# A change to a kernel

A Trainium2 kernel in raw Bass. Each change is traced through the code before it is run; then its result is given, and at the end why.

## The inputs

From the reference program:

~~~python
kernel_name = 'mk_cond_resid_d1_seqx_r2_babfcd'
_drawn_inputs = setup_inputs
def setup_inputs(seed: int=0):
    np.random.seed(seed)
    _w = jnp.asarray
    def _rec_inputs():
        import jax
        import jax.numpy as jnp
        _rk = jax.random.key(seed)
        x = 4.136e-05 + 0.9999 * jax.random.normal(jax.random.fold_in(_rk, 1), (128, 128, 512), jnp.float32)
        _lenS = 128 - jax.random.randint(jax.random.fold_in(_rk, 7), (128,), 0, max(1, 128 // 4) + 1, jnp.int32)
        _lenS2 = 128 - jax.random.randint(jax.random.fold_in(_rk, 8), (128,), 0, max(1, 128 // 4) + 1, jnp.int32)
        cond_1024 = -0.00499425 + 1.0058 * jax.random.normal(jax.random.fold_in(_rk, 11), (128, 512), jnp.float32)
        return (x, cond_1024)
    x, cond_1024 = _rec_inputs()
    def _L0_cond_setup():
        import jax, jax.numpy as jnp
        import numpy as np
        B, N, D, C = (32, 128, 512, 512)
        key = jax.random.key(seed)
        k1, k2, k3, k4 = jax.random.split(key, 4)
        scale = 1.0 / np.sqrt(D)
        return {'encoded_utterance': jax.random.normal(k1, (B, D), dtype=jnp.float32), 'element_embeddings': jax.random.normal(k2, (B, N, D), dtype=jnp.float32), 'weight_matrix': jax.random.normal(k3, (2 * D, C), dtype=jnp.float32) * scale, 'W_proj': jax.random.normal(k4, (D, D), dtype=jnp.float32) * scale, 'b_proj': jnp.zeros((D,), dtype=jnp.float32)}
    _L0_cond_all = _L0_cond_setup()
    _L0_cond_in = {k: v for k, v in _L0_cond_all.items() if k in ('weight_matrix', 'W_proj', 'b_proj')}
    del _L0_cond_all
    return {'x': x, 'cond_1024': cond_1024, 'L0_cond_weight_matrix': _L0_cond_in['weight_matrix'], 'L0_cond_W_proj': _L0_cond_in['W_proj'], 'L0_cond_b_proj': _L0_cond_in['b_proj']}
def setup_inputs(seed=0):
    import zlib
    import numpy as np
    out = dict(_drawn_inputs(seed))
    spreads = {'L0_cond_b_proj': (0.0, 0.1)}
    factors = {}
    for name, (base, spread) in spreads.items():
        noise = np.random.default_rng([zlib.crc32(name.encode()), seed]).standard_normal(out[name].shape)
        drawn = base * np.exp(spread * noise) if base else spread * noise
        out[name] = jnp.asarray(drawn.astype(out[name].dtype))
    for name, factor in factors.items():
        out[name] = (out[name] * factor).astype(out[name].dtype)
    return out
~~~

## The kernel

This version passes the check below. Parts that the changes do not touch are left out, as marked.

~~~python
from contextlib import ExitStack
import concourse.bass as bass
from concourse import mybir
F32 = mybir.dt.float32
F32R = mybir.dt.float32r
BF16 = mybir.dt.bfloat16
ALU = mybir.AluOpType
ACT = mybir.ActivationFunctionType
P = 128
# ... lines 10 to 18 stand in the diff
def build_cond_residual(nc, x, cond, weight_matrix, w_proj, b_proj, out):
    B, N, D = x.shape
    C = weight_matrix.shape[1]
    assert B == P and D == C == 4 * P
    NJ = D // P
    NM = B // Q
    T = TILES_PER_CHUNK
    H = C // 2
    TILE = NM * P
# ... lines 28 to 34 stand in the diff
    b_proj_dram = b_proj.rearrange("(p j) -> p j", j=NJ)
    x_dram = x.rearrange("(i m) n (q w) -> q i m n w", m=NM, q=NQ)
    with ExitStack() as ctx:
        def sb(name, shape, dt=F32):
            return ctx.enter_context(nc.sbuf_tensor(name, shape, dt))
        def sem(name):
            return ctx.enter_context(nc.semaphore(name))
        head_raw = sb("head_raw", [P, HEAD * TILE])
        quad_raw = [sb(f"quad_raw{s}", [P, QUAD * TILE]) for s in range(2)]
        work = [sb(f"work{s}", [P, 6 * S]) for s in range(2)]
        hi = [sb(f"hi{s}", [P, 7 * S], F32R) for s in range(2)]
        lo = [sb(f"lo{s}", [P, 7 * S], F32R) for s in range(2)]
        y = [sb(f"y{s}", [P, QUAD, C]) for s in range(2)]
        snap_rows = [sb(f"snap_rows{s}", [P, T * H]) for s in range(4)]
        snap2 = [rows[:, :].rearrange("p (t c) -> p t c", t=T) for rows in snap_rows[0:2]]
        snap5 = [rows[:, :].rearrange("p (t c) -> p t c", t=T) for rows in snap_rows[2:4]]
        w_e = sb("w_e", [P, NJ, C])
        w_hi = sb("w_hi", [P, NJ, C], F32R)
        w_lo = sb("w_lo", [P, NJ, C], F32R)
        t_hi = sb("t_hi", [P, 4, T, H], F32R)
        t_lo = sb("t_lo", [P, 4, T, H], F32R)
        w_proj_sb = sb("w_proj_sb", [P, NJ, C])
        w_u = sb("w_u", [P, NJ, C])
        b_proj_sb = sb("b_proj_sb", [P, NJ])
        cond_sb = sb("cond_sb", [B, D])
# ... lines 60 to 78 stand in the diff
        bias_psum = banks[3][:, 0, :]
        UP, A22, S1, S2, S3, S4 = 0, 2, 3, 4, 5, 6
        W_A22, W_S3, W_S2, W_S4 = 2, 3, 4, 5
        def slot(buf, at, count=1):
            return buf[:, at * S:(at + count) * S].rearrange("p (r b) -> p r b", b=P)
        a_up = [slot(work[s], 0, 2) for s in range(2)]
        a11 = [slot(work[s], 0) for s in range(2)]
        a12 = [slot(work[s], 1) for s in range(2)]
        a22 = [slot(work[s], W_A22) for s in range(2)]
        s3 = [slot(work[s], W_S3) for s in range(2)]
        s2 = [slot(work[s], W_S2) for s in range(2)]
# ... lines 90 to 112 stand in the diff
        ident_zeroed = sem("ident_zeroed")
        ident_ready = sem("ident_ready")
        cond_flipped = sem("cond_flipped")
        cond_ready = sem("cond_ready")
# ... lines 117 to 121 left out
        bias_copied = sem("bias_copied")
        bias_ready = sem("bias_ready")
        w_diag_ready = sem("w_diag_ready")
        w_hi_ready = [sem(f"w_hi_ready{j}") for j in range(NJ)]
        w_lo_ready = [sem(f"w_lo_ready{j}") for j in range(NJ)]
# ... lines 127 to 136 stand in the diff
        a21_turned = sem("a21_turned")
        a22_turned = sem("a22_turned")
        s1_ready = sem("s1_ready")
        s2_ready = sem("s2_ready")
        s3_ready = sem("s3_ready")
        s4_ready = sem("s4_ready")
        up_hi = sem("up_hi")
        a22_hi = sem("a22_hi")
        s1_hi = sem("s1_hi")
        s2_hi = sem("s2_hi")
# ... lines 147 to 151 left out
        s2_lo = sem("s2_lo")
# ... lines 153 to 162 left out
        b_seeded = sem("b_seeded")
        c_seeded = sem("c_seeded")
        snap2_taken = sem("snap2_taken")
        snap5_taken = sem("snap5_taken")
        c11_out = sem("c11_out")
        c12_out = sem("c12_out")
        c21_out = sem("c21_out")
        c22_out = sem("c22_out")
        b_end_seeded = sem("b_end_seeded")
        m2_end_done = sem("m2_end_done")
        c11_end_out = sem("c11_end_out")
        stored = [sem(f"stored{s}") for s in range(2)]
        last_stored = sem("last_stored")
        block = ctx.enter_context(nc.Block())
# ... lines 177 to 192 stand in the diff
                                 x_dram[q, :, :, bass.ds(HEAD + k * QUAD, QUAD), :]).then_inc(quad_loaded[p], 16)
            def load_direct(c):
                sp.dma_start(direct[:, c * T:(c + 1) * T, :],
                             x[:, c * T:(c + 1) * T, :]).then_inc(direct_loaded[c], 16)
            def load_w_e(n):
                sp.dma_start(w_e[:, 2 * n:2 * n + 2, :], w_e_dram[:, 2 * n:2 * n + 2, :]).then_inc(w_e_loaded[n], 16)
            sp.dma_start(cond_sb[:, :], cond).then_inc(cond_loaded, 16)
            for n in range(2):
                sp.dma_start(w_proj_sb[:, 2 * n:2 * n + 2, :],
                             w_proj_dram[:, 2 * n:2 * n + 2, :]).then_inc(w_proj_loaded[n], 16)
            load_direct(0)
            for n in range(2):
                load_w_e(n)
# ... lines 206 to 221 stand in the diff
                    load_quad(k + 2, p)
                if store:
                    sp.wait_ge(c12_out, k)
                    sp.wait_ge(c11_out, k)
                    sp.wait_ge(c21_out, k)
                    sp.dma_start(out[:, bass.ds(HEAD + (k - 1) * QUAD, QUAD), :],
                                 y[1 - p][:, :, :]).then_inc(stored[1 - p], 16)
            period(1, 1, True, True)
# ... lines 230 to 250 stand in the diff
            pool.memset(ident[:, :], 0.0).then_inc(ident_zeroed, 1)
# ... lines 252 to 282 stand in the diff
                pool.wait_ge(s3_hi, k + 1)
                pool.tensor_tensor(slot(lo[p], S3), s3[p], slot(hi[p], S3).bitcast(F32),
                                   ALU.subtract).then_inc(s3_lo, 1)
# ... lines 286 to 303 stand in the diff
            act.wait_ge(cond_flipped, 1)
            act.copy(cond_t[:, :, :], flip_psum).then_inc(cond_ready, 1)
            act.wait_ge(h_summed, 1)
            act.copy(h[:, :], h_psum).then_inc(h_ready, 1)
            for n in range(T):
                direct_hi(n)
# ... lines 310 to 340 stand in the diff
            def hi_s2(k, p, first):
                part(k, p, first, s2_ready, s2[p], S2, m6_done, s2_hi)
            def hi_a22(k, p, first):
                part(k, p, first, a22_turned, a22[p], A22, m4_done, a22_hi)
            def hi_s4(k, p, first):
                part(k, p, first, s4_ready, s4[p], S4, m3_done, s4_hi)
            def hi_s3(k, p, first):
# ... lines 348 to 361 stand in the diff
                act.copy(c_bank[p], bias_step[:, :].unsqueeze(1).to_broadcast([P, T, H])).then_inc(c_seeded, 1)
            def c21(k, p):
                act.wait_ge(m4_done, k + 1)
                act.copy(y[p][:, lower, left], a_bank[p]).then_inc(c21_out, 1)
# ... lines 366 to 372 stand in the diff
                early = first and p == 0
                if ahead:
                    seed_c(k + 1, 1 - p, early)
                    up(k + 1, 1 - p, early)
                act.wait_ge(m5_done, k + 1)
                if not first:
                    act.wait_ge(c22_out, k - 1)
                act.copy(snap5[p][:, :, :], c_bank[p]).then_inc(snap5_taken, 1)
                if not (first and p == 0):
                    c21(k - 1, 1 - p)
                if ahead:
                    seed_a(k + 1, 1 - p, early)
                    hi_s1(k + 1, 1 - p, early)
                act.wait_ge(m6_done, k + 1)
                if not first:
                    act.wait_ge(c12_out, k - 1)
                act.copy(snap2[p][:, :, :], a_bank[p]).then_inc(snap2_taken, 1)
                if ahead:
                    hi_s2(k + 1, 1 - p, early)
                    hi_a22(k + 1, 1 - p, early)
                    hi_s4(k + 1, 1 - p, early)
                    hi_s3(k + 1, 1 - p, early)
# ... lines 395 to 405 stand in the diff
            period(0, 0, True, True)
            period(1, 1, True, True)
# ... lines 408 to 488 stand in the diff
                dve.wait_ge(snap5_taken, k + 1)
                dve.tensor_tensor(y[p][:, lower, right], a_bank[p], snap5[p][:, :, :], ALU.add).then_inc(c22_out, 1)
            dve.memset(zeros[:, :], 0.0).then_inc(zeros_ready, 1)
            def add_identity(j):
                dve.wait_ge(w_e_loaded[j // 2], 16)
                diag = w_e[:, j, :].rearrange("p (a r) -> p a r", r=NJ)[:, :, j]
                dve.tensor_tensor(diag, diag, ident[:, :], ALU.add).then_inc(w_diag_ready, 1)
            def split_direct(n):
                dve.wait_ge(direct_hi_ready, n + 1)
                dve.tensor_tensor(x_lo[n // T][:, n % T, :, :], direct_psum[n % T],
                                  x_hi[n // T][:, n % T, :, :].bitcast(F32), ALU.subtract).then_inc(direct_lo_ready, 1)
            def split_w(j):
                dve.wait_ge(w_hi_ready[j], 1)
                dve.tensor_tensor(w_lo[:, j, :], w_e[:, j, :], w_hi[:, j, :].bitcast(F32),
                                  ALU.subtract).then_inc(w_lo_ready[j], 1)
            dve.wait_ge(ident_ready, 1)
            add_identity(0)
            dve.wait_ge(w_diag_ready, 1)
            dve.tensor_copy(w_hi[:, 0, :], w_e[:, 0, :]).then_inc(w_hi_ready[0], 1)
            split_direct(0)
            add_identity(1)
            split_direct(1)
            add_identity(2)
# ... lines 512 to 551 stand in the diff
                for _ in range(count):
                    pe.matmul(banks[3][:, 0, :], zeros[:, 0:P], zeros[:, :], start=True, stop=True)
            def flip(psum, cols, done):
                for j in range(NJ):
                    last = pe.transpose(psum[:, j, :], cols[:, j, :], ident[:, :])
                last.then_inc(done, 1)
            def by_j(rows):
# ... lines 559 to 566 left out
            for j in range(NJ):
                pe.wait_ge(w_proj_loaded[j // 2], 16)
                last = pe.matmul(h_psum, cond_t[:, j, :], w_proj_sb[:, j, :], start=(j == 0), stop=(j == NJ - 1))
            last.then_inc(h_summed, 1)
            for t in range(T):
                pe.wait_ge(direct_loaded[0], 16)
# ... lines 573 to 578 left out
            for j in range(NJ + 1):
                if j < NJ:
# ... lines 581 to 585 left out
                    for t in range(T):
                        if j == 0:
                            pe.wait_ge(direct_lo_ready, t + 1)
                        product(t, x_lo[0], w_hi, j)
                if j == NJ - 1:
                    for t in range(T):
                        pe.wait_ge(direct_loaded[1], 16)
                        flip(direct_psum[t], by_j(direct[:, T + t, :]), direct_flipped)
                if j > 0:
                    pe.wait_ge(w_lo_ready[j - 1], 1)
                    for t in range(T):
                        last = product(t, x_hi[0], w_lo, j - 1, last=(j == NJ))
            last.then_inc(multiplied, 1)
            def plain(c):
                for t in range(T):
                    for j in range(NJ):
                        pe.matmul(banks[c][:, t, :], x_hi[c][:, t, j, :], w_hi[:, j, :], start=(j == 0), stop=False)
                        pe.matmul(banks[c][:, t, :], x_hi[c][:, t, j, :], w_lo[:, j, :], start=False, stop=False)
# ... lines 604 to 623 stand in the diff
                    for j in range(T):
                        pe.matmul(psum[:, t, :], a_hi[:, 2 * j + t, :], b_hi[:, j, :], start=False, stop=False,
                                  skip_group_check=True)
                        pe.matmul(psum[:, t, :], a_hi[:, 2 * j + t, :], b_lo[:, j, :], start=False, stop=False,
                                  skip_group_check=True)
                        last = pe.matmul(psum[:, t, :], a_lo[:, 2 * j + t, :], b_hi[:, j, :], start=False,
                                         stop=(j == T - 1), skip_group_check=True)
                return last
            def b_of(w, e, cols):
                return w[:, 2 * e:2 * e + 2, cols]
            def m1(k, p):
                pe.wait_ge(up_lo, k + 1)
                pe.wait_ge(a_seeded, k + 1)
                three_passes(a_bank[p], slot(hi[p], UP), slot(lo[p], UP),
                             b_of(w_hi, 0, left), b_of(w_lo, 0, left)).then_inc(m1_done, 1)
            def m5(k, p):
                pe.wait_ge(s1_lo, k + 1)
                pe.wait_ge(c_seeded, k + 1)
                three_passes(c_bank[p], slot(hi[p], S1), slot(lo[p], S1), t_hi[:, 0], t_lo[:, 0]).then_inc(m5_done, 1)
            def m4(k, p):
                pe.wait_ge(a22_lo, k + 1)
                pe.wait_ge(c22_out, k + 1)
                three_passes(a_bank[p], slot(hi[p], A22), slot(lo[p], A22), t_hi[:, 3], t_lo[:, 3]).then_inc(m4_done, 1)
            def m6(k, p):
                pe.wait_ge(s2_lo, k + 1)
                pe.wait_ge(b_seeded, k + 1)
                three_passes(a_bank[p], slot(hi[p], S2), slot(lo[p], S2), t_hi[:, 1], t_lo[:, 1]).then_inc(m6_done, 1)
            def m2(k, p):
                three_passes(b_bank, slot(hi[p], UP + 1), slot(lo[p], UP + 1),
                             b_of(w_hi, 1, left), b_of(w_lo, 1, left)).then_inc(m2_done, 1)
            def m3(k, p):
                pe.wait_ge(s4_lo, k + 1)
                pe.wait_ge(snap5_taken, k + 1)
                three_passes(c_bank[p], slot(hi[p], S4), slot(lo[p], S4),
                             b_of(w_hi, 1, right), b_of(w_lo, 1, right)).then_inc(m3_done, 1)
            def m7(k, p):
                pe.wait_ge(s3_lo, k + 1)
                pe.wait_ge(snap2_taken, k + 1)
                three_passes(a_bank[p], slot(hi[p], S3), slot(lo[p], S3), t_hi[:, 2], t_lo[:, 2]).then_inc(m7_done, 1)
            def period(k, p, first):
                m1(k, p)
                if first:
                    pe.wait_ge(t_lo_ready, 1)
                m5(k, p)
                if not first:
                    m4(k - 1, 1 - p)
                if first:
                    pe.wait_ge(t_lo_ready, 2)
                m6(k, p)
                m2(k, p)
                m3(k, p)
                if first:
                    pe.wait_ge(t_lo_ready, 3)
                m7(k, p)
            period(0, 0, True)
            pe.wait_ge(t_lo_ready, 4)
            period(1, 1, False)
# ... lines 681 to 700 stand in the diff
    import numpy as np
    import concourse.bacc as bacc
    from concourse.bass_utils import run_bass_kernel_spmd
    nc = bacc.Bacc("TRN2", target_bir_lowering=False, num_devices=1)
# ... lines 705 to 713 left out
~~~

## The check

Each version is built for the chip and then run in the instruction-level simulator with its race detector on. The run must end, and the outputs must be finite and agree with the reference within bounds. A version can fail by a data race, a semaphore race, a deadlock, NaN or inf, wrong values, a read of memory that it has not written, or a refusal by the build. The simulator fills memory that was never written with NaN and refuses most reads of bytes that still belong to an earlier tile.

## Change 1, to the kernel above

~~~diff
--- before.py
+++ after.py
@@ -10,9 +10,8 @@
 Q = 32
 NQ = P // Q
 TILES_PER_CHUNK = 2
-HEAD_CHUNKS = 4
+HEAD_CHUNKS = 2
 QUAD = 4
-DIRECT = 2
 WARM_UP = 6
 WARM_ON = 3
 WARM_LATE = 2
@@ -28,7 +27,7 @@
     S = QUAD * P
     HEAD = HEAD_CHUNKS * T
     QUADS = (N - HEAD) // QUAD
-    assert T == 2 and HEAD == 2 * QUAD and HEAD + QUADS * QUAD == N and QUADS % 2 == 0
+    assert T == 2 and HEAD == QUAD and HEAD + QUADS * QUAD == N and QUADS % 2 == 1
     w_u_dram = weight_matrix[0:D, :].rearrange("(p j) c -> p j c", j=NJ)
     w_e_dram = weight_matrix[D:2 * D, :].rearrange("(p j) c -> p j c", j=NJ)
     w_proj_dram = w_proj.rearrange("(p j) c -> p j c", j=NJ)
@@ -60,19 +59,18 @@
         cond_t = sb("cond_t", [P, NJ, B])
         u_t = sb("u_t", [P, NJ, B])
         bias = sb("bias", [P, C])
+        t_sum = sb("t_sum", [P, 4, T, H])
         bias_step = sb("bias_step", [P, H])
         ident = sb("ident", [P, P])
         zeros = sb("zeros", [P, C], BF16)
         scratch = sb("scratch", [P, 1])
         banks = [ctx.enter_context(nc.psum_tensor(f"banks{s}", [P, T, C], F32)) for s in range(4)]
         def of_chunk(bufs, c):
-            return bufs[c // 2][:, c % 2 * T * S:(c % 2 + 1) * T * S].rearrange("p (t j b) -> p t j b", t=T, j=NJ)
-        x_t = [of_chunk(work, c) for c in range(HEAD_CHUNKS)]
+            return bufs[1][:, c * T * S:(c + 1) * T * S].rearrange("p (t j b) -> p t j b", t=T, j=NJ)
         x_hi = [of_chunk(hi, c) for c in range(HEAD_CHUNKS)]
         x_lo = [of_chunk(lo, c) for c in range(HEAD_CHUNKS)]
-        t_sum = [work[n // 2][:, (4 + n % 2) * S:(5 + n % 2) * S].rearrange("p (j c) -> p j c", j=T) for n in range(4)]
         h = snap_rows[0]
-        direct = head_raw[:, 0:DIRECT * T * TILE].rearrange("p (n d) -> p n d", n=DIRECT * T)
+        direct = head_raw[:, :].rearrange("p (n d) -> p n d", n=HEAD)
         direct_psum = [banks[2][:, t, :].rearrange("p (j b) -> p j b", j=NJ) for t in range(T)]
         flip_psum = banks[3][:, 1, :].rearrange("p (j b) -> p j b", j=NJ)
         h_psum = banks[3][:, 0, :]
@@ -90,23 +88,23 @@
         s4 = [slot(work[s], W_S4) for s in range(2)]
         def bank(n):
             return banks[n // 2][:, n % 2, :]
-        a21 = bank(0).rearrange("p (r b) -> p r b", b=P)
-        s1 = bank(1).rearrange("p (r b) -> p r b", b=P)
-        a_bank = [bank(2).rearrange("p (t c) -> p t c", t=T), bank(6).rearrange("p (t c) -> p t c", t=T)]
-        c_bank = [bank(3).rearrange("p (t c) -> p t c", t=T), bank(5).rearrange("p (t c) -> p t c", t=T)]
-        b_bank = bank(4).rearrange("p (t c) -> p t c", t=T)
-        b_bank_end = bank(7).rearrange("p (t c) -> p t c", t=T)
+        a21 = bank(4).rearrange("p (r b) -> p r b", b=P)
+        s1 = bank(5).rearrange("p (r b) -> p r b", b=P)
+        a_bank = [bank(6).rearrange("p (t c) -> p t c", t=T), bank(2).rearrange("p (t c) -> p t c", t=T)]
+        c_bank = [bank(1).rearrange("p (t c) -> p t c", t=T), bank(3).rearrange("p (t c) -> p t c", t=T)]
+        b_bank = bank(0).rearrange("p (t c) -> p t c", t=T)
+        b_bank_end = c_bank[1]
         left, right = slice(0, H), slice(H, C)
         upper, lower = slice(0, T), slice(T, 2 * T)
         cond_loaded = sem("cond_loaded")
         w_proj_loaded = [sem(f"w_proj_loaded{n}") for n in range(2)]
         b_proj_loaded = sem("b_proj_loaded")
         w_e_loaded = [sem(f"w_e_loaded{n}") for n in range(2)]
-        direct_loaded = [sem(f"direct_loaded{c}") for c in range(DIRECT)]
+        direct_loaded = [sem(f"direct_loaded{c}") for c in range(HEAD_CHUNKS)]
         direct_flipped = sem("direct_flipped")
         direct_hi_ready = sem("direct_hi_ready")
         w_u_loaded = sem("w_u_loaded")
-        head_loaded = [sem(f"head_loaded{n}") for n in range(HEAD_CHUNKS)]
+        first_loaded = [sem(f"first_loaded{n}") for n in range(2)]
         quad_loaded = [sem(f"quad_loaded{s}") for s in range(2)]
         zeros_ready = sem("zeros_ready")
         scratch_written = sem("scratch_written")
@@ -127,10 +125,7 @@
         t_summed = sem("t_summed")
         t_hi_ready = sem("t_hi_ready")
         t_lo_ready = sem("t_lo_ready")
-        turned = sem("turned")
-        head_hi_ready = sem("head_hi_ready")
         direct_lo_ready = sem("direct_lo_ready")
-        head_lo_ready = sem("head_lo_ready")
         multiplied = sem("multiplied")
         evacuated = sem("evacuated")
         up_turned = sem("up_turned")
@@ -177,16 +172,16 @@
         LOADS = NQ * 16
         def raw_rows(buf, count):
             return buf[:, 0:count * TILE].rearrange("p (m n w) -> p m n w", m=NM, n=count)
-        def head_chunk(c):
-            return head_raw[:, c * T * TILE:(c + 1) * T * TILE].rearrange("p (m n w) -> p m n w", m=NM, n=T)
+        def first_half(n):
+            return quad_raw[0][:, n * T * TILE:(n + 1) * T * TILE].rearrange("p (m n w) -> p m n w", m=NM, n=T)
         def stores_before(k, p):
-            return (k - p) * 8 + 16
+            return (k + p) * 8
         @block.sync
         def _(sp):
-            def load_head(c):
+            def load_first(n):
                 for q in range(NQ):
-                    sp.dma_start(head_chunk(c)[Q * q:Q * (q + 1)],
-                                 x_dram[q, :, :, c * T:(c + 1) * T, :]).then_inc(head_loaded[c], 16)
+                    sp.dma_start(first_half(n)[Q * q:Q * (q + 1)],
+                                 x_dram[q, :, :, HEAD + n * T:HEAD + (n + 1) * T, :]).then_inc(first_loaded[n], 16)
             def load_quad(k, p):
                 for q in range(NQ):
                     sp.dma_start(raw_rows(quad_raw[p], QUAD)[Q * q:Q * (q + 1)],
@@ -206,16 +201,13 @@
             load_direct(1)
             sp.dma_start(b_proj_sb[:, :], b_proj_dram).then_inc(b_proj_loaded, 16)
             sp.dma_start(w_u[:, :, :], w_u_dram).then_inc(w_u_loaded, 16)
-            load_head(2)
-            load_head(3)
-            load_quad(0, 0)
+            load_first(0)
+            load_first(1)
             load_quad(1, 1)
-            sp.wait_ge(evacuated, 2)
-            sp.dma_start(out[:, 0:QUAD, :], y[0][:, :, :]).then_inc(stored[0], 16)
             sp.wait_ge(a22_turned, 1)
             load_quad(2, 0)
             sp.wait_ge(evacuated, HEAD_CHUNKS)
-            sp.dma_start(out[:, QUAD:2 * QUAD, :], y[1][:, :, :]).then_inc(stored[1], 16)
+            sp.dma_start(out[:, 0:HEAD, :], y[1][:, :, :]).then_inc(stored[1], 16)
             def period(k, p, load, store):
                 if load:
                     sp.wait_ge(a22_turned, k + 1)
@@ -230,21 +222,22 @@
             with sp.Fori(1, QUADS // 2 - 1) as it:
                 for p in range(2):
                     period(it * 2 + p, p, True, True)
-            period(QUADS - 2, 0, False, True)
-            period(QUADS - 1, 1, False, True)
+            period(QUADS - 3, 0, True, True)
+            period(QUADS - 2, 1, False, True)
+            period(QUADS - 1, 0, False, True)
             n = N - QUAD
             sp.wait_ge(c11_out, QUADS)
-            sp.dma_start(out[:, n, left], y[1][:, 0, left]).then_inc(last_stored, 16)
+            sp.dma_start(out[:, n, left], y[0][:, 0, left]).then_inc(last_stored, 16)
             sp.wait_ge(c22_out, QUADS)
-            sp.dma_start(out[:, n + T:n + QUAD, right], y[1][:, lower, right]).then_inc(last_stored, 16)
+            sp.dma_start(out[:, n + T:n + QUAD, right], y[0][:, lower, right]).then_inc(last_stored, 16)
             sp.wait_ge(c12_out, QUADS)
-            sp.dma_start(out[:, n:n + T, right], y[1][:, upper, right]).then_inc(last_stored, 16)
+            sp.dma_start(out[:, n:n + T, right], y[0][:, upper, right]).then_inc(last_stored, 16)
             sp.wait_ge(c21_out, QUADS)
-            sp.dma_start(out[:, n + T:n + QUAD, left], y[1][:, lower, left]).then_inc(last_stored, 16)
+            sp.dma_start(out[:, n + T:n + QUAD, left], y[0][:, lower, left]).then_inc(last_stored, 16)
             sp.wait_ge(c11_end_out, 1)
-            sp.dma_start(out[:, n + 1, left], y[1][:, 1, left]).then_inc(last_stored, 16)
-            sp.wait_ge(stored[0], 16 * (QUADS // 2 + 1))
-            sp.wait_ge(stored[1], 16 * (QUADS // 2))
+            sp.dma_start(out[:, n + 1, left], y[0][:, 1, left]).then_inc(last_stored, 16)
+            sp.wait_ge(stored[0], 16 * (QUADS // 2))
+            sp.wait_ge(stored[1], 16 * (QUADS // 2 + 1))
             sp.wait_ge(last_stored, 16 * 5)
         @block.gpsimd
         def _(pool):
@@ -252,31 +245,29 @@
             pool.wait_ge(ident_zeroed, 1)
             pool.affine_select(out=ident[:, :], in_=ident[:, :], compare_op=ALU.not_equal, fill=1.0,
                                base=0, pattern=[[-1, P]], channel_multiplier=1).then_inc(ident_ready, 1)
-            b_of = w_e[:, :, :].rearrange("p (e j) (h c) -> p e h j c", e=2, h=2)
-            b11, b12, b21, b22 = b_of[:, 0, 0], b_of[:, 0, 1], b_of[:, 1, 0], b_of[:, 1, 1]
-            pool.wait_ge(w_lo_ready[NJ - 1], 1)
-            pool.tensor_tensor(t_sum[0], b12, b11, ALU.subtract).then_inc(t_summed, 1)
-            pool.tensor_tensor(t_sum[2], b22, b12, ALU.subtract).then_inc(t_summed, 1)
-            pool.wait_ge(t_summed, 1)
-            pool.tensor_tensor(t_sum[1], b22, t_sum[0], ALU.subtract).then_inc(t_summed, 1)
-            pool.wait_ge(t_summed, 3)
-            pool.tensor_tensor(t_sum[3], b21, t_sum[1], ALU.subtract).then_inc(t_summed, 1)
+            def split_t(n):
+                pool.wait_ge(t_hi_ready, n + 1)
+                pool.tensor_tensor(t_lo[:, n, :, :], t_sum[:, n, :, :], t_hi[:, n, :, :].bitcast(F32),
+                                   ALU.subtract).then_inc(t_lo_ready, 1)
             for n in range(4):
-                pool.wait_ge(t_hi_ready, n + 1)
-                pool.tensor_tensor(t_lo[:, n, :, :], t_sum[n], t_hi[:, n, :, :].bitcast(F32),
-                                   ALU.subtract).then_inc(t_lo_ready, 1)
-            for c in range(2, HEAD_CHUNKS):
-                pool.wait_ge(head_hi_ready, c - 1)
-                pool.tensor_tensor(x_lo[c], x_t[c], x_hi[c].bitcast(F32), ALU.subtract).then_inc(head_lo_ready, 1)
-            def prepare(k, p):
+                split_t(n)
+            def prepare(k, p, first=False):
                 pool.wait_ge(up_hi, k + 1)
                 pool.tensor_tensor(slot(lo[p], UP, 2), a_up[p], slot(hi[p], UP, 2).bitcast(F32),
                                    ALU.subtract).then_inc(up_lo, 1)
-                pool.wait_ge(s2_ready, k + 1)
-                pool.tensor_tensor(s4[p], a12[p], s2[p], ALU.subtract).then_inc(s4_ready, 1)
-                pool.wait_ge(s2_hi, k + 1)
-                pool.tensor_tensor(slot(lo[p], S2), s2[p], slot(hi[p], S2).bitcast(F32),
-                                   ALU.subtract).then_inc(s2_lo, 1)
+                def sum_s4():
+                    pool.wait_ge(s2_ready, k + 1)
+                    pool.tensor_tensor(s4[p], a12[p], s2[p], ALU.subtract).then_inc(s4_ready, 1)
+                def split_s2():
+                    pool.wait_ge(s2_hi, k + 1)
+                    pool.tensor_tensor(slot(lo[p], S2), s2[p], slot(hi[p], S2).bitcast(F32),
+                                       ALU.subtract).then_inc(s2_lo, 1)
+                if first:
+                    split_s2()
+                    sum_s4()
+                else:
+                    sum_s4()
+                    split_s2()
                 pool.wait_ge(s4_hi, k + 1)
                 pool.tensor_tensor(slot(lo[p], S4), s4[p], slot(hi[p], S4).bitcast(F32),
                                    ALU.subtract).then_inc(s4_lo, 1)
@@ -286,18 +277,16 @@
                 pool.wait_ge(a22_hi, k + 1)
                 pool.tensor_tensor(slot(lo[p], A22), a22[p], slot(hi[p], A22).bitcast(F32),
                                    ALU.subtract).then_inc(a22_lo, 1)
-            prepare(0, 0)
+            prepare(0, 0, True)
             prepare(1, 1)
             with pool.Fori(1, QUADS // 2) as it:
                 for p in range(2):
                     prepare(it * 2 + p, p)
+            prepare(QUADS - 1, 0)
         @block.scalar
         def _(act):
             act.wait_ge(zeros_ready, 1)
             act.activation(scratch[:, :], zeros[:, 0:1], ACT.Gelu).then_inc(scratch_written, 1)
-            def head_hi(c):
-                act.wait_ge(turned, c - 1)
-                act.copy(x_hi[c], x_t[c]).then_inc(head_hi_ready, 1)
             def direct_hi(n):
                 act.wait_ge(direct_flipped, n + 1)
                 act.copy(x_hi[n // T][:, n % T, :, :], direct_psum[n % T]).then_inc(direct_hi_ready, 1)
@@ -310,31 +299,32 @@
             for j in range(1, NJ):
                 act.wait_ge(w_diag_ready, j + 1)
                 act.copy(w_hi[:, j, :], w_e[:, j, :]).then_inc(w_hi_ready[j], 1)
-            for n in range(T, DIRECT * T):
-                direct_hi(n)
             act.wait_ge(h_flipped, 1)
             act.wait_ge(b_proj_loaded, 16)
             for j in range(NJ):
                 last = act.activation(u_t[:, j, :], flip_psum[:, j, :], ACT.Gelu, bias=b_proj_sb[:, j:j + 1])
             last.then_inc(u_ready, 1)
-            for n in range(4):
-                act.wait_ge(t_summed, 4)
-                act.copy(t_hi[:, n, :, :], t_sum[n]).then_inc(t_hi_ready, 1)
-            head_hi(2)
-            head_hi(3)
+            def hi_t(n):
+                act.wait_ge(t_summed, (1, 3, 2, 4)[n])
+                act.copy(t_hi[:, n, :, :], t_sum[:, n, :, :]).then_inc(t_hi_ready, 1)
+            hi_t(0)
+            for n in range(T, HEAD):
+                direct_hi(n)
+            for n in range(1, 4):
+                hi_t(n)
             def up(k, p, first):
                 act.wait_ge(up_turned, k + 1)
-                if first:
-                    act.wait_ge(multiplied, 2 * p + 1)
-                else:
+                if not first:
                     act.wait_ge(m2_done, k - 1)
+                elif p == 1:
+                    act.wait_ge(multiplied, HEAD_CHUNKS)
                 act.copy(slot(hi[p], UP, 2), a_up[p]).then_inc(up_hi, 1)
             def part(k, p, first, ready, source, at, used, done):
                 act.wait_ge(ready, k + 1)
-                if first:
-                    act.wait_ge(multiplied, 2 * p + 2)
-                else:
+                if not first:
                     act.wait_ge(used, k - 1)
+                elif p == 1:
+                    act.wait_ge(multiplied, HEAD_CHUNKS)
                 act.copy(slot(hi[p], at), source).then_inc(done, 1)
             def hi_s1(k, p, first):
                 part(k, p, first, s1_ready, s1, S1, m5_done, s1_hi)
@@ -348,14 +338,15 @@
                 part(k, p, first, s3_ready, s3[p], S3, m7_done, s3_hi)
             def seed_a(k, p, first):
                 if first:
-                    act.wait_ge(evacuated, (2, 4)[p])
-                    act.wait_ge(bias_copied, 1)
+                    act.wait_ge(bias_ready, 1)
+                    if p == 1:
+                        act.wait_ge(evacuated, HEAD_CHUNKS)
                 else:
                     act.wait_ge(c21_out, k - 1)
                 act.copy(a_bank[p], bias[:, left].unsqueeze(1).to_broadcast([P, T, H])).then_inc(a_seeded, 1)
             def seed_c(k, p, first):
                 if first:
-                    act.wait_ge(evacuated, (2, 3)[p])
+                    act.wait_ge(evacuated, p + 1)
                     act.wait_ge(bias_ready, 1)
                 else:
                     act.wait_ge(c12_out, k - 1)
@@ -366,7 +357,7 @@
             def period(k, p, first, ahead):
                 act.wait_ge(m1_done, k + 1)
                 if first and p == 0:
-                    act.wait_ge(evacuated, 3)
+                    act.wait_ge(evacuated, 1)
                 else:
                     act.wait_ge(c11_out, k)
                 act.copy(b_bank, a_bank[p]).then_inc(b_seeded, 1)
@@ -395,11 +386,11 @@
                 act.wait_ge(m2_done, k + 1)
                 act.wait_ge(stored[p], stores_before(k, p))
                 act.copy(y[p][:, upper, left], b_bank).then_inc(c11_out, 1)
+            up(0, 0, True)
             seed_a(0, 0, True)
-            seed_c(0, 0, True)
-            up(0, 0, True)
             hi_a22(0, 0, True)
             hi_s1(0, 0, True)
+            seed_c(0, 0, True)
             hi_s2(0, 0, True)
             hi_s3(0, 0, True)
             hi_s4(0, 0, True)
@@ -408,81 +399,90 @@
             with act.Fori(1, QUADS // 2 - 1) as it:
                 for p in range(2):
                     period(it * 2 + p, p, False, True)
-            period(QUADS - 2, 0, False, True)
+            period(QUADS - 3, 0, False, True)
+            period(QUADS - 2, 1, False, True)
             end = QUADS - 1
             act.wait_ge(m1_done, QUADS)
             act.wait_ge(c11_out, end)
-            act.copy(b_bank[:, 0, :], a_bank[1][:, 0, :]).then_inc(b_seeded, 1)
-            act.copy(b_bank_end[:, 1, :], a_bank[1][:, 1, :]).then_inc(b_end_seeded, 1)
+            act.copy(b_bank[:, 0, :], a_bank[0][:, 0, :]).then_inc(b_seeded, 1)
+            act.wait_ge(c12_out, end)
+            act.copy(b_bank_end[:, 1, :], a_bank[0][:, 1, :]).then_inc(b_end_seeded, 1)
             act.wait_ge(m5_done, QUADS)
             act.wait_ge(c22_out, end - 1)
-            act.copy(snap5[1][:, :, :], c_bank[1]).then_inc(snap5_taken, 1)
-            c21(end - 1, 0)
+            act.copy(snap5[0][:, :, :], c_bank[0]).then_inc(snap5_taken, 1)
+            c21(end - 1, 1)
             act.wait_ge(m6_done, QUADS)
             act.wait_ge(c12_out, end - 1)
-            act.copy(snap2[1][:, :, :], a_bank[1]).then_inc(snap2_taken, 1)
+            act.copy(snap2[0][:, :, :], a_bank[0]).then_inc(snap2_taken, 1)
             act.wait_ge(m2_done, QUADS)
-            act.wait_ge(stored[1], stores_before(end, 1))
-            act.copy(y[1][:, 0, left], b_bank[:, 0, :]).then_inc(c11_out, 1)
-            c21(end, 1)
+            act.wait_ge(stored[0], stores_before(end, 0))
+            act.copy(y[0][:, 0, left], b_bank[:, 0, :]).then_inc(c11_out, 1)
+            c21(end, 0)
             act.wait_ge(m2_end_done, 1)
-            act.copy(y[1][:, 1, left], b_bank_end[:, 1, :]).then_inc(c11_end_out, 1)
+            act.copy(y[0][:, 1, left], b_bank_end[:, 1, :]).then_inc(c11_end_out, 1)
         @block.vector
         def _(dve):
             def transpose(out_, in_):
                 return dve.transpose(out_, in_)
-            def turn_chunk(c):
-                dve.wait_ge(head_loaded[c], LOADS)
-                for t in range(T):
-                    last = transpose(x_t[c][:, t, :, :].rearrange("p j (i m) -> p m j i", m=NM),
-                                     head_chunk(c)[:, :, t, :].rearrange("p m (k j) -> p m j k", k=Q))
-                last.then_inc(turned, 1)
             def evacuate(c):
                 dve.wait_ge(multiplied, c + 1)
-                dve.tensor_tensor(y[c // 2][:, c % 2 * T:(c % 2 + 1) * T, :], banks[c][:, :, :],
+                dve.tensor_tensor(y[1][:, c * T:(c + 1) * T, :], banks[c][:, :, :],
                                   bias[:, :].unsqueeze(1).to_broadcast([P, T, C]), ALU.add).then_inc(evacuated, 1)
-            def turn_quad(k, p, first):
-                dve.wait_ge(quad_loaded[p], (k - p) * (LOADS // 2) + LOADS)
-                rows = raw_rows(quad_raw[p], QUAD)
-                high = rows[:, :, upper, :].rearrange("p m n (k j) -> p m j (n k)", k=Q)
-                low = rows[:, :, lower, :].rearrange("p m n (k j) -> p m j (n k)", k=Q)
-                by_block = "p (j r) (i m) -> p m j (r i)"
+            by_block = "p (j r) (i m) -> p m j (r i)"
+            def raw_tiles(p, n, first):
+                if first and p == 0:
+                    rows = first_half(n)
+                else:
+                    rows = raw_rows(quad_raw[p], QUAD)[:, :, n * T:(n + 1) * T, :]
+                return rows.rearrange("p m n (k j) -> p m j (n k)", k=Q)
+            def turn_up(k, p, first):
+                if first and p == 0:
+                    dve.wait_ge(first_loaded[0], LOADS)
+                else:
+                    dve.wait_ge(quad_loaded[p], (k + p) * (LOADS // 2))
                 if not first:
                     dve.wait_ge(s4_ready, k - 1)
-                elif p == 1:
-                    dve.wait_ge(head_lo_ready, 1)
-                transpose(a_up[p].rearrange(by_block, r=T, m=NM), high).then_inc(up_turned, 1)
+                transpose(a_up[p].rearrange(by_block, r=T, m=NM), raw_tiles(p, 0, first)).then_inc(up_turned, 1)
+            def turn_low(k, p, first):
+                low = raw_tiles(p, 1, first)
                 if first and p == 0:
-                    dve.wait_ge(evacuated, 1)
+                    dve.wait_ge(first_loaded[1], LOADS)
+                    dve.wait_ge(direct_lo_ready, HEAD)
                 else:
                     dve.wait_ge(s3_ready, k)
                 transpose(a21.rearrange(by_block, r=T, m=NM), low[:, :, 0:2, :]).then_inc(a21_turned, 1)
                 if not first:
                     dve.wait_ge(a22_lo, k - 1)
-                elif p == 1:
-                    dve.wait_ge(head_lo_ready, 2)
                 transpose(a22[p].rearrange(by_block, r=T, m=NM), low[:, :, 2:4, :]).then_inc(a22_turned, 1)
-            def combine_quad(k, p, first):
+            def sum_s1(k, p, first):
                 dve.wait_ge(a21_turned, k + 1)
                 dve.wait_ge(a22_turned, k + 1)
                 if not (first and p == 0):
                     dve.wait_ge(s1_lo, k)
                     dve.wait_ge(s2_ready, k)
                 dve.tensor_tensor(s1, a21, a22[p], ALU.add).then_inc(s1_ready, 1)
+            def sum_s3(k, p, first):
                 dve.wait_ge(up_turned, k + 1)
                 if not first:
                     dve.wait_ge(s3_lo, k - 1)
                 dve.tensor_tensor(s3[p], a11[p], a21, ALU.subtract).then_inc(s3_ready, 1)
+            def sum_s2(k, p):
                 dve.wait_ge(s1_hi, k + 1)
-                if first:
-                    dve.wait_ge(t_lo_ready, 2 * p + 2)
+                dve.wait_ge(up_turned, k + 1)
                 dve.tensor_tensor(s2[p], s1, a11[p], ALU.subtract).then_inc(s2_ready, 1)
+            def split_s1(k, p):
                 dve.tensor_tensor(slot(lo[p], S1), s1, slot(hi[p], S1).bitcast(F32),
                                   ALU.subtract).then_inc(s1_lo, 1)
-            def c12(k, p):
+            def combine_quad(k, p, first):
+                sum_s1(k, p, first)
+                sum_s3(k, p, first)
+                sum_s2(k, p)
+                split_s1(k, p)
+            def c12(k, p, first=False):
                 dve.wait_ge(m3_done, k + 1)
                 dve.wait_ge(snap2_taken, k + 1)
-                dve.wait_ge(stored[p], stores_before(k, p))
+                if not (first and p == 0):
+                    dve.wait_ge(stored[p], stores_before(k, p))
                 dve.tensor_tensor(y[p][:, upper, right], c_bank[p], snap2[p][:, :, :], ALU.add).then_inc(c12_out, 1)
             def c22(k, p):
                 dve.wait_ge(m7_done, k + 1)
@@ -512,40 +512,51 @@
             add_identity(3)
             for j in range(NJ):
                 split_w(j)
-            for n in range(T, DIRECT * T):
+            b_of = w_e[:, :, :].rearrange("p (e j) (h c) -> p e h j c", e=2, h=2)
+            b11, b12, b21, b22 = b_of[:, 0, 0], b_of[:, 0, 1], b_of[:, 1, 0], b_of[:, 1, 1]
+            dve.wait_ge(w_diag_ready, NJ)
+            dve.tensor_tensor(t_sum[:, 0, :, :], b12, b11, ALU.subtract).then_inc(t_summed, 1)
+            dve.tensor_tensor(t_sum[:, 2, :, :], b22, b12, ALU.subtract).then_inc(t_summed, 1)
+            dve.wait_ge(t_summed, 1)
+            dve.tensor_tensor(t_sum[:, 1, :, :], b22, t_sum[:, 0, :, :], ALU.subtract).then_inc(t_summed, 1)
+            dve.wait_ge(t_summed, 3)
+            dve.tensor_tensor(t_sum[:, 3, :, :], b21, t_sum[:, 1, :, :], ALU.subtract).then_inc(t_summed, 1)
+            for n in range(T, HEAD):
                 split_direct(n)
-            turn_chunk(2)
-            turn_chunk(3)
+            turn_up(0, 0, True)
             dve.wait_ge(bias_summed, 1)
             dve.tensor_copy(bias[:, :], bias_psum).then_inc(bias_copied, 1)
             dve.wait_ge(bias_copied, 1)
             dve.tensor_tensor(bias_step[:, :], bias_psum[:, right], bias[:, left], ALU.subtract).then_inc(bias_ready, 1)
+            turn_low(0, 0, True)
+            sum_s1(0, 0, True)
             evacuate(0)
+            sum_s2(0, 0)
+            split_s1(0, 0)
+            sum_s3(0, 0, True)
             evacuate(1)
-            turn_quad(0, 0, True)
-            combine_quad(0, 0, True)
-            evacuate(2)
-            turn_quad(1, 1, True)
-            evacuate(3)
-            def period(k, p, first, ahead):
+            turn_up(1, 1, True)
+            turn_low(1, 1, True)
+            def period(k, p, first):
                 if not (first and p == 0):
                     c22(k - 1, 1 - p)
-                if ahead:
-                    early = first and p == 0
-                    if not early:
-                        turn_quad(k + 1, 1 - p, early)
-                    combine_quad(k + 1, 1 - p, early)
-                c12(k, p)
-            period(0, 0, True, True)
-            period(1, 1, True, True)
+                early = first and p == 0
+                if not early:
+                    turn_up(k + 1, 1 - p, False)
+                    turn_low(k + 1, 1 - p, False)
+                combine_quad(k + 1, 1 - p, early)
+                c12(k, p, first)
+            period(0, 0, True)
+            period(1, 1, True)
             with dve.Fori(1, QUADS // 2 - 1) as it:
                 for p in range(2):
-                    period(it * 2 + p, p, False, True)
-            period(QUADS - 2, 0, False, True)
-            c22(QUADS - 2, 0)
-            dve.wait_ge(stored[1], stores_before(QUADS - 1, 1))
-            c22(QUADS - 1, 1)
-            c12(QUADS - 1, 1)
+                    period(it * 2 + p, p, False)
+            period(QUADS - 3, 0, False)
+            period(QUADS - 2, 1, False)
+            c22(QUADS - 2, 1)
+            dve.wait_ge(stored[0], stores_before(QUADS - 1, 0))
+            c22(QUADS - 1, 0)
+            c12(QUADS - 1, 0)
         @block.tensor
         def _(pe):
             def warm(count):
@@ -604,20 +615,18 @@
                         last = pe.matmul(banks[c][:, t, :], x_lo[c][:, t, j, :], w_hi[:, j, :], start=False,
                                          stop=(j == NJ - 1))
                     yield last
-            pe.wait_ge(direct_lo_ready, DIRECT * T)
-            *_, last = plain(1)
-            last.then_inc(multiplied, 1)
             pe.wait_ge(w_u_loaded, 16)
             pe.wait_ge(u_ready, 1)
             for j in range(NJ):
                 last = pe.matmul(bias_psum, u_t[:, j, :], w_u[:, j, :], start=(j == 0), stop=(j == NJ - 1))
             last.then_inc(bias_summed, 1)
-            pe.wait_ge(head_lo_ready, 1)
-            *_, last = plain(2)
-            last.then_inc(multiplied, 1)
-            pe.wait_ge(head_lo_ready, 2)
-            pe.wait_ge(bias_ready, 1)
-            *_, last = plain(3)
+            pe.wait_ge(direct_lo_ready, HEAD)
+            for t in range(T):
+                for j in range(NJ):
+                    pe.matmul(banks[1][:, t, :], x_hi[1][:, t, j, :], w_hi[:, j, :], start=(j == 0), stop=False)
+                    pe.matmul(banks[1][:, t, :], x_hi[1][:, t, j, :], w_lo[:, j, :], start=False, stop=False)
+                    last = pe.matmul(banks[1][:, t, :], x_lo[1][:, t, j, :], w_hi[:, j, :], start=False,
+                                     stop=(j == NJ - 1))
             last.then_inc(multiplied, 1)
             def three_passes(psum, a_hi, a_lo, b_hi, b_lo, tiles=range(T)):
                 for t in tiles:
@@ -681,20 +690,21 @@
             with pe.Fori(1, QUADS // 2 - 1) as it:
                 for p in range(2):
                     period(it * 2 + p, p, False)
-            period(QUADS - 2, 0, False)
+            period(QUADS - 3, 0, False)
+            period(QUADS - 2, 1, False)
             def m2_end(psum, t):
-                return three_passes(psum, slot(hi[1], UP + 1), slot(lo[1], UP + 1),
+                return three_passes(psum, slot(hi[0], UP + 1), slot(lo[0], UP + 1),
                                     b_of(w_hi, 1, left), b_of(w_lo, 1, left), [t])
             end = QUADS - 1
-            m1(end, 1)
-            m5(end, 1)
-            m4(end - 1, 0)
+            m1(end, 0)
+            m5(end, 0)
+            m4(end - 1, 1)
             pe.wait_ge(b_end_seeded, 1)
-            m6(end, 1)
+            m6(end, 0)
             m2_end(b_bank, 0).then_inc(m2_done, 1)
-            m7(end, 1)
-            m3(end, 1)
-            m4(end, 1)
+            m7(end, 0)
+            m3(end, 0)
+            m4(end, 0)
             m2_end(b_bank_end, 1).then_inc(m2_end_done, 1)
 _INS = ["x", "cond_1024", "L0_cond_weight_matrix", "L0_cond_W_proj", "L0_cond_b_proj"]
 def kernel(**inputs):
~~~

### Trace

1. Hunks in order.
   - Constants: HEAD_CHUNKS 4→2, `DIRECT` dropped, HEAD == QUAD, QUADS odd.
   - `t_sum` gets its own SBUF tensor, `x_t` goes, and both head chunks of `x_hi`/`x_lo` live in `hi[1]`/`lo[1]`.
   - PSUM banks are renumbered and `b_bank_end = c_bank[1]`.
   - Semaphores: `first_loaded` replaces `head_loaded`; `turned`, `head_hi_ready` and `head_lo_ready` go.
   - SP: `load_first`, the head store from `y[1]`, new tails, `stores_before = (k + p) * 8`.
   - Pool: the T sums leave, `split_t` stays, `prepare` gains a first order and a tail.
   - ACT: `hi_t` thresholds, first-trip waits, start order, tail.
   - DVE: T sums arrive; `turn_quad` and `combine_quad` are cut into parts and interleaved with `evacuate`.
   - PE: bias moves before chunk 1; tail parity flips.

2. Sizes. HEAD = 4 and QUADS = (128-4)/4 = 31, which is odd, so the assert holds. `head_raw` falls from 8 to 4 tiles of 2 KiB (-8 KiB); `t_sum` adds 4·2·256·4 B = 8 KiB. Net growth is zero.

3. Trip counts. The loop `Fori(1, QUADS // 2 - 1)` runs it = 1..13, so k = 2..27. SP, ACT, DVE and PE then add 28 (p=0) and 29 (p=1), and the tail treats 30 (p=0). Pool runs 0, 1, then 2..29, then `prepare(QUADS - 1, 0)` = 30. Each engine covers quads 0..30 once. The last load is `load_quad(30, 0)` in period 28, tiles 124..127, in bounds.

4. Do load counts match? Quad 0 counts on `first_loaded` (4·16 = 64 = LOADS each). `quad_loaded[0]` gets 64 from quad 2; `turn_up(2, 0)` waits (2+0)·32 = 64. `quad_loaded[1]`: quad 1 waits 2·32 = 64, quad 3 waits 128. Quad 30 waits 960 = 15 loads of 64. Quad 2 reloads `quad_raw[0]` only after `a22_turned` 1, behind both first reads in the DVE queue. The counts agree.

5. Store counts. `stored[1]`: head, then quads 1..29, 16 stores = 16·(QUADS // 2 + 1). `stored[0]`: quads 0..28, 15 stores = 16·15. `stores_before(1,1)` = 16, the head store; (2,0) = 16, quad 0; (30,0) = 240, quad 28. For quad 0 ACT waits for zero, which is met at once, and `c12` skips its wait; `y[0]` has no earlier user, since `evacuate` writes `y[1]`. At the tail DVE waits 240 before `c22(QUADS - 1, 0)`.

6. Bank reuse: is a bank rewritten while its start-up user still reads?
   - a21 = 4 and s1 = 5 are `direct_psum`. `turn_low(0)` first does `dve.wait_ge(direct_lo_ready, HEAD)`; the fourth split follows `direct_hi(3)`, so both readers are finished.
   - a_bank[0] = 6 held `bias_psum`; `seed_a(0)` waits `bias_ready`, raised by the last read of it.
   - c_bank[0] = 1 and b_bank = 0 held chunk 0: `seed_c(0)` waits `evacuated` 1 and period 0 waits `evacuated` 1.
   - a_bank[1] = 2 and c_bank[1] = 3 held chunk 1: both seeds wait 2.
   During `evacuate(1)` DVE is on 2 and 3 while ACT and PE use 0, 1, 6 and ACT reads 5. No pair shares a bank.

7. Do accumulations onto ACT seeds still add? `three_passes` uses start=False. The Trainium skill's PSUM page says a matmul without first_mm adds where the written-bit is set, and that engine writes leave bits alone. Banks 2 and 3 get full 512-column start matmuls in the printed chunk 1, and bank 6 in the bias matmul. Banks 0 and 1 come from chunk 0 through `product`, whose lines are left out. The bits stay set, so the seeds are added to.

8. `b_bank_end` = bank 3. Its last ordinary reader is `c12(29, 1)`. ACT does `act.wait_ge(c12_out, end)` with end = 30, exactly 29's increment. Could that hang? `c12(29)` needs m3(29), snap2(29), and `combine_quad(30)` ahead of it; the latter needs `hi_s1(30)`, which ACT issues in period 29 before the tail. PE meets `b_end_seeded` only after m4(29), while m3(29) is already past. The wait is met.

9. `hi[1]`/`lo[1]`: the head uses elements 0..2047. `up(1)` and `part(1)` wait `multiplied` 2, raised by the last chunk 1 matmul, and PE matmuls complete in program order. Pool writes `lo[1]` after `up_hi` 2, DVE after `s1_hi` 2; both inherit the wait. `hi[0]`/`lo[0]` have no earlier user, so the missing wait at p=0 exposes nothing. `work` no longer carries head or T data, so the removed `t_lo_ready` and `head_lo_ready` waits guarded nothing left.

10. T sums. DVE increments in order t0, t2, t1, t3; `hi_t` waits (1,3,2,4), so n=1 waits for the third and n=2 for the second. The skill's VectorE page warns that same-engine read-after-write needs a semaphore: `w_diag_ready` NJ precedes the w_e reads, `t_summed` 1 precedes t1 and 3 precedes t3. Pool splits after `t_hi_ready` n+1.

11. Start-up cycle. ACT: u, `hi_t(0)`, `direct_hi(2..3)`, `hi_t(1..3)`, `up(0)`. DVE: `split_w`, T sums, `split_direct(2..3)`, `turn_up(0)`, bias. PE: chunk 0, bias (u_ready), chunk 1 (`direct_lo_ready` 4). The T sums depend only on w_e, direct 2..3 on PE's earlier flips, and u on `h_flipped`, whose flip lines are left out. PE's reflip of `direct_psum` follows `direct_lo_ready` 1 and 2. Then `sum_s2(0)` needs `s1_hi` 1, which ACT issues before `seed_c(0)`; `seed_c(0)` needs `evacuate(0)`, already ahead in DVE. No loop closes.

12. First Pool order: `split_s2` waits `s2_hi` 1, then s4; ACT issues `hi_s2`, `hi_s3`, `hi_s4`, and only the last needs s4. `hi_s3(0)` needs `sum_s3(0)`, which DVE runs before `evacuate(1)`. `sum_s2` carries its own `up_turned` wait and reads s1 after `s1_hi`, which follows `s1_ready`. `turn_low(1)` waits `s3_ready` 1 before overwriting a21. `turn_up(2)` waits `s4_ready` 1, the last reader of a12.

13. Layout. `first_half` keeps (m n w) with n=2, and `raw_tiles` reads the same view; n strides 128 = 32·4, so (n k) merges as in the full quad. The new operands are fp32 SBUF on DVE, and Pool touches no PSUM.

14. Weighing: no fault remains on the printed lines. The riskiest new access is the bank 3 seed for the last product, closed by `act.wait_ge(c12_out, end)`. What stays unseen is the left-out prelude on PE. The forecast is a pass.

Verdict before the run: it passes the check (chance of passing: 86 in 100).

### Result

The version passed the check.

## Why change 1 passed

A near version failed with a data race:

~~~text
PsumBankConflict: PSUM bank conflict (core 0): DVE READ(banks2) and the earlier Activation READ(banks2) both use PSUM bank 5, partitions 0-31, and nothing orders them: the earlier instruction is Activation instruction #22 and engine DVE is only synchronized with Activation instructions through #15.
Prior Instruction I-341 : ACT TensorCopy wait:S[s1_ready]>=1 out=[dt.float32r@hi0_set+1536:[[3584, 128], [1, 512]]] in=[dt.float32@banks2_set+512:[[1024, 128], [1, 512]]]  update:S[s1_hi]++1
[cut]
~~~

From that version to this one:

~~~diff
--- before.py
+++ after.py
@@ -468,9 +468,8 @@
                 dve.tensor_tensor(s3[p], a11[p], a21, ALU.subtract).then_inc(s3_ready, 1)
             def sum_s2(k, p):
-                dve.wait_ge(s1_ready, k + 1)
+                dve.wait_ge(s1_hi, k + 1)
                 dve.wait_ge(up_turned, k + 1)
                 dve.tensor_tensor(s2[p], s1, a11[p], ALU.subtract).then_inc(s2_ready, 1)
             def split_s1(k, p):
-                dve.wait_ge(s1_hi, k + 1)
                 dve.tensor_tensor(slot(lo[p], S1), s1, slot(hi[p], S1).bitcast(F32),
                                   ALU.subtract).then_inc(s1_lo, 1)
~~~

The place that breaks most easily is the shared bank of `s1`, `bank(5)`. ACT reads it in `hi_s1` (`act.copy(slot(hi[p], at), source)`, done = `s1_hi`), and DVE reads it in `sum_s2` and `split_s1`. Both reads become possible once `s1_ready` rises. The line that keeps them apart is `dve.wait_ge(s1_hi, k + 1)` in `sum_s2`, ahead of DVE's first read of `s1` after `sum_s1`.

In the near version that wait stood one function later, in `split_s1`, and `sum_s2` waited only on `s1_ready` and `up_turned`, both of which DVE itself raises. Its message shows the result: the ACT copy waiting `S[s1_ready]>=1`, reading `banks2_set+512` and updating `s1_hi`, against a DVE read of `banks2`, PSUM bank 5, with nothing ordering them. The DVE instruction is not printed, but `split_s1` waited on `s1_hi` and the start-up reads of bank 5 come before `sum_s1` in the DVE queue, so `sum_s2` is the only DVE read of that bank left unordered against the copy.

The deciding rule is in the message and in the Trainium skill's PSUM page: two engines on one bank and quadrant collide, reads against reads included. In the passing order, `split_s1` follows `sum_s2` in the DVE queue, so one wait covers both. The next `sum_s1` waits `s1_lo` and `s2_ready`, so the bank is rewritten only after those reads.

The trace in hindsight. The forecast was right. Step 12 decided it, noting that `sum_s2` "reads s1 after `s1_hi`", though it used this for data order and never named the read-against-read conflict on bank 5.

Step 6 is false: "ACT reads 5" during `evacuate(1)`. `sum_s2(0, 0)` precedes `evacuate(1)` in the DVE queue and waits `s1_hi` 1, so ACT's bank 5 read for quad 0 is finished, and quad 1's needs a later `sum_s1`. The conclusion there stands.

Steps 7 and 11 rested partly on left-out lines (`product`, the `h_flipped` flip). The pass settles those doubts for the simulator: seeds in banks 0 and 1 are added to, and the start-up does not hang. On the chip: not run.

To carry over. When a change splits or reorders work on a PSUM bank read by two engines, check that a wait orders the two reads against each other; a wait on the producer alone leaves them free to collide.
